# A change to a kernel

A Trainium2 kernel in Tile. Each change is traced through the code before it is run; then its result is given, and at the end why.

## The inputs

The reference program's inputs, by name, type and shape:

~~~text
x: float32 [3327, 256]
adj: float32 [3327, 3327]
L0_gnn_W: float32 [256, 256]
L0_gnn_b: float32 [256]
L0_ffn_Wg: float32 [8, 256]
L0_ffn_bg: float32 [8]
L0_ffn_W1: float32 [8, 1024, 256]
L0_ffn_b1: float32 [8, 1024]
L0_ffn_W2: float32 [8, 256, 1024]
L0_ffn_b2: float32 [8, 256]
L1_gnn_W_proj: float32 [256, 256]
L1_gnn_b_proj: float32 [256]
L1_gnn_W_gcn: float32 [256, 256]
L1_gnn_b_gcn: float32 [256]
L1_ffn_router_w: float32 [8, 256]
L1_ffn_w1: float32 [8, 256, 256]
L1_ffn_b1: float32 [8, 256]
L1_ffn_w2: float32 [8, 256, 256]
L1_ffn_b2: float32 [8, 256]
~~~

## The kernel

This version passes the check below.

~~~python
from contextlib import ExitStack
import concourse.bass as bass
import concourse.tile as tile
from concourse import mybir
from concourse._compat import with_exitstack
from concourse.bass import ds, ts
from concourse.masks import make_identity
F32 = mybir.dt.float32
BF16 = mybir.dt.bfloat16
I32 = mybir.dt.int32
AF = mybir.ActivationFunctionType
ALU = mybir.AluOpType
AX = mybir.AxisListType
PSUM = bass.MemoryType.PSUM
SP = mybir.EngineType.SP
N = 3327
P = 128
NT = 26
NP = NT * P
D = 256
DC = D // P
E = 8
H = 1024
PW = 256
NPAN = NP // PW
NCHUNK = 2
CJ = NT // NCHUNK
RING = 6
PIECE = CJ * PW
TOPK = 700
GROUP = 32
TINY = 1e-30
EPS = 1e-5
K = 2
SB = 256
SG = SB // P
AWAY = 4 * SB
PAIRS_MAX = K * NP // SB
SINGLES = E
WT, ID = D, D + 1
RW = D + 2
SPARE = K * NP
EARLY_PAN = 9
EARLY = 8
LATE_PAIRS = PAIRS_MAX - EARLY
LATE = LATE_PAIRS + SINGLES
YROWS = SPARE + (LATE + E) * SB
FIXED = (4, 6)
def late_order(fixed):
    gap = LATE_PAIRS // fixed
    order = []
    for q in range(LATE_PAIRS):
        order.append(q)
        if (q + 1) % gap == 0 and (q + 1) // gap <= fixed:
            order.append(LATE_PAIRS + (q + 1) // gap - 1)
    return order + list(range(LATE_PAIRS + fixed, LATE))
FREE_PAN = NPAN - RING // NCHUNK
assert K * EARLY_PAN * PW >= E * (SB - 1) + EARLY * SB
PAIRS = [(t, 2) for t in range(0, NT, 2)]
FOURS = [(0, 2)] + [(t, 4) for t in range(2, NT, 4)]
@with_exitstack
def gnn_moe_two_layers(
    ctx: ExitStack,
    tc: tile.TileContext,
    x_in: bass.AP,
    adjT: bass.AP,
    adj: bass.AP,
    g0_w: bass.AP,
    g0_b: bass.AP,
    f0_wgT: bass.AP,
    f0_bg: bass.AP,
    f0_w1T: bass.AP,
    f0_b1: bass.AP,
    f0_w2T: bass.AP,
    f0_b2: bass.AP,
    g1_wp: bass.AP,
    g1_bp: bass.AP,
    g1_wg: bass.AP,
    g1_bg: bass.AP,
    f1_rT: bass.AP,
    f1_w1: bass.AP,
    f1_b1: bass.AP,
    f1_w2: bass.AP,
    f1_b2: bass.AP,
    out: bass.AP,
):
    nc = tc.nc
    const = ctx.enter_context(tc.tile_pool(name="const", bufs=1))
    state = ctx.enter_context(tc.tile_pool(name="state", bufs=1))
    work = ctx.enter_context(tc.tile_pool(name="work", bufs=3))
    dram = ctx.enter_context(tc.tile_pool(name="dram", bufs=1, space=bass.MemoryType.DRAM))
    psh = ctx.enter_context(tc.tile_pool(name="psh", bufs=2, space=PSUM))
    psy = ctx.enter_context(tc.tile_pool(name="psy", bufs=4, space=PSUM))
    pst = ctx.enter_context(tc.tile_pool(name="pst", bufs=2, space=PSUM))
    x = state.tile([P, NT, D], F32, name="x")
    s = state.tile([P, NT, D], F32, name="s")
    ring = [state.tile([P, PIECE], F32, name=f"ring{i}") for i in range(RING)]
    cum = state.tile([P, NT + 1, E], BF16, name="cum")
    for t in range(0, NT, 4):
        n = min(4, NT - t)
        nc.sync.dma_start(out=x[:, t : t + n, :], in_=x_in[:, t : t + n, :])
    ident = const.tile([P, P], F32, name="ident")
    make_identity(nc, ident)
    ones = const.tile([P, 1], F32, name="ones")
    nc.gpsimd.memset(ones, 1.0)
    ones_sq = const.tile([P, P], BF16, name="ones_sq")
    nc.gpsimd.memset(ones_sq, 1.0)
    before = const.tile([P, P], BF16, name="before")
    nc.gpsimd.memset(before, 1.0)
    nc.gpsimd.affine_select(
        out=before,
        in_=before,
        compare_op=ALU.is_gt,
        fill=0.0,
        base=0,
        pattern=[[1, P]],
        channel_multiplier=-1,
    )
    lower = const.tile([P, E, E], F32, name="lower")
    nc.gpsimd.memset(lower, 0.0)
    upto = const.tile([P, E, E], F32, name="upto")
    nc.gpsimd.memset(upto, 0.0)
    for e in range(E):
        if e:
            nc.gpsimd.memset(lower[:, e, 0:e], 1.0)
        nc.gpsimd.memset(upto[:, e, 0 : e + 1], 1.0)
    which = const.tile([P, K, E], F32, name="which")
    for k in range(K):
        nc.gpsimd.memset(which[:, k, :], float(k))
    def counting(name, n, step):
        i = const.tile([P, n], I32, name=name + "_i")
        nc.gpsimd.iota(i, pattern=[[step, n]], base=0, channel_multiplier=0)
        f = const.tile([P, n], F32, name=name)
        nc.vector.tensor_copy(f, i)
        return f
    starts = counting("starts", E, NP)
    blocks = counting("blocks", LATE_PAIRS, 1)
    slots = counting("slots", LATE_PAIRS, SB)
    slots1 = counting("slots1", SINGLES, P)
    rows = counting("rows", NP // SB, SB)
    ids_i = const.tile([P, NT, K], I32, name="ids_i")
    nc.gpsimd.iota(ids_i, pattern=[[K * P, NT], [1, K]], base=0, channel_multiplier=K)
    ids = const.tile([P, NT, K], F32, name="ids")
    nc.vector.tensor_copy(ids, ids_i)
    spare_i = const.tile([P, LATE, SG], I32, name="spare_i")
    nc.gpsimd.iota(spare_i, pattern=[[SB, LATE], [P, SG]], base=SPARE, channel_multiplier=1)
    spare = const.tile([P, LATE, SG], F32, name="spare")
    nc.vector.tensor_copy(spare, spare_i)
    slot_i = const.tile([P, SG], I32, name="slot_i")
    nc.gpsimd.iota(slot_i, pattern=[[P, SG]], base=-AWAY, channel_multiplier=1)
    slot = const.tile([P, SG], F32, name="slot")
    nc.vector.tensor_copy(slot, slot_i)
    early_table = const.tile([P, 2, EARLY], I32, name="early_table")
    done = const.tile([P, E], F32, name="done")
    rows_written, early_rows, outputs, last_product = [], [], [], []
    after = mybir.DependencyInfo(mybir.DependencyClass.Sync, mybir.DependencyReason.DATA)
    def follow(later, earlier):
        for o in earlier:
            tc.add_manual_dep(later.ins, o.ins.name, after, reason="same rows of DRAM")
    def by_feature(name, w, t=None):
        if t is None:
            t = const.tile([P, DC, w.shape[1]], F32, name=name)
        nc.gpsimd.dma_start(out=t, in_=w.rearrange("(c p) n -> p c n", p=P))
        return t
    def on_all_partitions(name, b):
        t = const.tile([P, b.shape[1]], F32, name=name)
        nc.gpsimd.dma_start(out=t, in_=b.partition_broadcast(P))
        return t
    def plain(name, a):
        t = const.tile(list(a.shape), F32, name=name)
        nc.gpsimd.dma_start(out=t, in_=a)
        return t
    proj_sb = by_feature("proj_sb", g0_w)
    gnn_b_sb = on_all_partitions("gnn_b_sb", g0_b[0:1, :])
    f0_bg_sb = on_all_partitions("f0_bg_sb", f0_bg[0:1, :])
    gate = state.tile([P, E, D], F32, name="gate")
    f1_r_sb = by_feature("f1_r_sb", f1_rT)
    gates = []
    def load_gate(g):
        nc.gpsimd.dma_start(
            out=gate.rearrange("p e d -> p (e d)"),
            in_=g.rearrange("e d -> (e d)").unsqueeze(0).partition_broadcast(P),
        )
    g1_bp_sb = plain("g1_bp_sb", g1_bp)
    g1_wg_sb = by_feature("g1_wg_sb", g1_wg)
    last_normalized = []
    def statistics(t0, n):
        st = work.tile([P, n, 6], F32, name="ln_st")
        mv = work.tile([P, n, 2], F32, name="ln_mv")
        for g in range(n):
            nc.vector.bn_stats(out=st[:, g, :], in_=x[:, t0 + g, :])
            nc.vector.bn_aggr(out=mv[:, g, :], in_=st[:, g, :])
        ve = work.tile([P, n], F32, name="ln_ve")
        nc.vector.tensor_scalar(ve, mv[:, :, 1], EPS, None, ALU.add)
        half = work.tile([P, n], I32, name="ln_half")
        nc.vector.tensor_scalar(half, ve.bitcast(I32), 1, None, ALU.logical_shift_right)
        guess = work.tile([P, n], I32, name="ln_guess")
        nc.vector.tensor_scalar(guess, half, -1.0, float(0x5F3759DF), ALU.mult, ALU.add)
        rs = guess.bitcast(F32)
        nw = work.tile([P, n], F32, name="ln_nw")
        for _ in range(3):
            nc.vector.scalar_tensor_tensor(nw, rs, -0.5, rs, ALU.mult, ALU.mult)
            nc.vector.tensor_tensor(nw, nw, ve, ALU.mult)
            nc.vector.scalar_tensor_tensor(rs, nw, 1.5, rs, ALU.add, ALU.mult)
        return mv, rs
    def layernorm(t0, n, stats=None, at=0):
        mv, rs = stats or statistics(t0, n)
        xn = work.tile([P, n, K, RW], F32, name="xn")
        for g in range(n):
            last_normalized[:] = [nc.vector.tensor_scalar(
                xn[:, g, 0, 0:D], x[:, t0 + g, :], mv[:, at + g, 0:1], rs[:, at + g : at + g + 1],
                ALU.subtract, ALU.mult,
            )]
        return xn
    def by_features(xn, n):
        xnT = work.tile([P, DC, n * P], F32, name="xnT", bufs=2)
        pt = pst.tile([P, DC, n * P], F32, name="pt", tag="pt")
        for g in range(n):
            for c in range(DC):
                nc.tensor.transpose(pt[:, c, ts(g, P)], xn[:, g, 0, ts(c, P)], ident)
        nc.scalar.copy(xnT, pt)
        return xnT
    def node_features(i, lhsT, w_sb):
        ps = psy.tile([P, D], F32, name="ps_s", tag="py")
        for c in range(DC):
            nc.tensor.matmul(
                ps, lhsT=lhsT[:, c, :], rhs=w_sb[:, c, :], start=(c == 0), stop=(c == DC - 1)
            )
        return nc.scalar.copy(s[:, i, :], ps)
    def add_relu(x_tile, ps, b_sb):
        t = work.tile([P, D], F32, name="gnn_t", bufs=2)
        nc.vector.tensor_tensor(t, ps, b_sb, ALU.add)
        nc.vector.scalar_tensor_tensor(x_tile, t, 0.0, x_tile, ALU.max, ALU.add)
    def filtered(a):
        nc.vector.scalar_tensor_tensor(a, a, 0.0, a, ALU.max, ALU.mult)
        nc.scalar.activation(a, a, AF.Tanh)
    def piece(pan, k):
        return ring[(pan * NCHUNK + k) % RING].rearrange("p (c w) -> p c w", w=PW)
    last_piece = []
    def load_panel(pan, prepare):
        for k in range(NCHUNK):
            a = piece(pan, k)
            d = nc.sync.dma_start(out=a, in_=adjT[pan, k])
            last_piece[:] = [d]
            prepare(pan, k, a)
    def aggregate(b_sb, prepare, after, loaded=0, count=None):
        for pan in range(NPAN):
            while loaded < min(pan + RING // NCHUNK, NPAN):
                load_panel(loaded, prepare)
                loaded += 1
            chunks = [piece(pan, k) for k in range(NCHUNK)]
            if count:
                count(pan, chunks)
            ps = [psy.tile([P, D], F32, name="ps_g", tag="py") for _ in range(PW // P)]
            for k in range(NCHUNK):
                for it in range(PW // P):
                    for c in range(CJ):
                        j = k * CJ + c
                        nc.tensor.matmul(
                            ps[it],
                            lhsT=chunks[k][:, c, ts(it, P)],
                            rhs=s[:, j, :],
                            start=(j == 0),
                            stop=(j == NT - 1),
                        )
            for it in range(PW // P):
                add_relu(x[:, pan * (PW // P) + it, :], ps[it], b_sb)
            after(pan)
    def rows_of(a, t0, n):
        return a[t0 * P : (t0 + n) * P, :].rearrange("(n p) d -> p n d", p=P)
    def scores(xn, n):
        sc = work.tile([P, n, E], F32, name="rt_sc")
        for g in range(n):
            for e in range(E):
                product = work.tile([P, D], F32, name="rt_product", bufs=1)
                nc.vector.scalar_tensor_tensor(
                    product, xn[:, g, 0, 0:D], 1.0, gate[:, e, :], ALU.mult, ALU.mult,
                    accum_out=sc[:, g, e : e + 1],
                )
        return sc
    def scores_by_product(xnT, n, w_sb):
        pg = pst.tile([P, n, E], F32, name="pg", tag="pt")
        for g in range(n):
            for c in range(DC):
                nc.tensor.matmul(
                    pg[:, g, :],
                    lhsT=xnT[:, c, ts(g, P)],
                    rhs=w_sb[:, c, :],
                    start=(c == 0),
                    stop=(c == DC - 1),
                )
        sc = work.tile([P, n, E], F32, name="rt_sc")
        nc.vector.tensor_copy(sc, pg)
        return sc
    def top_two(sc, n):
        mine = sc.unsqueeze(3).to_broadcast([P, n, E, E])
        others = sc.unsqueeze(2).to_broadcast([P, n, E, E])
        gt = work.tile([P, n, E, E], F32, name="rt_gt", bufs=2)
        eq = work.tile([P, n, E, E], F32, name="rt_eq", bufs=2)
        nc.vector.tensor_tensor(gt, others, mine, ALU.is_gt)
        nc.vector.tensor_tensor(eq, others, mine, ALU.is_equal)
        nc.vector.tensor_tensor(
            eq, eq, lower.unsqueeze(1).to_broadcast([P, n, E, E]), ALU.mult
        )
        nc.vector.tensor_tensor(gt, gt, eq, ALU.add)
        rank = work.tile([P, n, E], F32, name="rt_rank")
        nc.vector.tensor_reduce(rank, gt, AX.X, ALU.add)
        both = work.tile([P, n, E], BF16, name="rt_both")
        nc.vector.tensor_scalar(both, rank, float(K), None, ALU.is_lt)
        sel = work.tile([P, n, K, E], F32, name="rt_sel")
        nc.vector.tensor_tensor(
            sel,
            rank.unsqueeze(2).to_broadcast([P, n, K, E]),
            which.unsqueeze(1).to_broadcast([P, n, K, E]),
            ALU.is_equal,
        )
        return sel, chosen(sel, sc, n), both
    def chosen(sel, values, n):
        m = work.tile([P, n, K, E], F32, name="rt_m")
        nc.vector.tensor_tensor(
            m, sel, values.unsqueeze(2).to_broadcast([P, n, K, E]), ALU.mult
        )
        v = work.tile([P, n, K], F32, name="rt_v")
        nc.vector.tensor_reduce(v, m, AX.X, ALU.add)
        return v
    def weights(sc, xn, n, bias=None):
        if bias is not None:
            nc.vector.tensor_tensor(sc, sc, bias.unsqueeze(1).to_broadcast([P, n, E]), ALU.add)
        sel, top, both = top_two(sc, n)
        d = work.tile([P, n], F32, name="rt_d")
        nc.vector.tensor_tensor(d, top[:, :, 1], top[:, :, 0], ALU.subtract)
        nc.scalar.activation(d, d, AF.Exp)
        w = xn[:, :, :, WT]
        nc.vector.tensor_scalar(w[:, :, 0], d, 1.0, None, ALU.add)
        nc.vector.reciprocal(w[:, :, 0], w[:, :, 0])
        nc.vector.tensor_tensor(w[:, :, 1], w[:, :, 0], d, ALU.mult)
        return sel, both
    routed = []
    def list_waiting():
        while routed:
            list_tokens(*routed.pop(0))
    def list_tokens(xn, sel, both, t0, n, xlist, group):
        nc.gpsimd.tensor_copy(xn[:, :, 1, 0:D], xn[:, :, 0, 0:D])
        nc.gpsimd.tensor_copy(xn[:, :, :, ID], ids[:, t0 : t0 + n, :])
        pr = pst.tile([P, n, E], F32, name="pr", tag="pt")
        for g in range(n):
            i = t0 + g
            nc.tensor.matmul(pr[:, g, :], lhsT=before, rhs=both[:, g, :], start=True, stop=False)
            nc.tensor.matmul(pr[:, g, :], lhsT=ones_sq, rhs=cum[:, i, :], start=False, stop=True)
            nc.vector.tensor_tensor(cum[:, i + 1, :], cum[:, i, :], both[:, g, :], ALU.add)
        row = work.tile([P, n, E], F32, name="rt_row")
        nc.vector.tensor_tensor(
            row, pr, starts.unsqueeze(1).to_broadcast([P, n, E]), ALU.add
        )
        idx = work.tile([P, n * K], I32, name="rt_idx")
        nc.vector.tensor_copy(idx, chosen(sel, row, n).rearrange("p n k -> p (n k)"))
        for g in range(n):
            for k in range(K):
                q = g * K + k
                d = scatter(xlist, idx[:, q : q + 1], xn[:, g, k, :], "rows" + group)
                tc.declare_no_dep(d.ins, group="early" + group, reason="not rows of full blocks")
                rows_written.append(d)
    def scatter(a, index, rows_, group):
        d = nc.gpsimd.indirect_dma_start(
            out=a[:, :],
            out_offset=bass.IndirectOffsetOnAxis(ap=index, axis=0),
            in_=rows_,
            in_offset=None,
        )
        tc.declare_no_dep(d.ins, group=group, reason="all have rows of their own")
        tc.add_to_no_dep_group(group, d.ins)
        return d
    def tokens(routed):
        pc = pst.tile([P, E], F32, name="pc", tag="pt")
        nc.tensor.matmul(pc, lhsT=ones_sq, rhs=cum[:, routed, :], start=True, stop=True)
        cnt = work.tile([P, E], F32, name="pl_cnt", bufs=1)
        nc.vector.tensor_copy(cnt, pc)
        return cnt
    def parts_of(cnt, less, name):
        nr = rows.shape[1]
        lim = work.tile([P, E], F32, name="pl_lim", bufs=1)
        nc.vector.tensor_scalar(lim, cnt, float(-less), None, ALU.add)
        more = work.tile([P, E, nr], F32, name="pl_more", bufs=1)
        nc.vector.tensor_tensor(
            more,
            lim.unsqueeze(2).to_broadcast([P, E, nr]),
            rows.unsqueeze(1).to_broadcast([P, E, nr]),
            ALU.is_gt,
        )
        nb = work.tile([P, E], F32, name=name, bufs=1)
        nc.vector.tensor_reduce(nb, more, AX.X, ALU.add)
        return nb
    def steps(nb, n):
        ee = work.tile([P, E, E], F32, name="pl_ee", bufs=1)
        nc.vector.tensor_tensor(ee, upto, nb.unsqueeze(1).to_broadcast([P, E, E]), ALU.mult)
        end = work.tile([P, E], F32, name="pl_end", bufs=1)
        nc.vector.tensor_reduce(end, ee, AX.X, ALU.add)
        past = work.tile([P, n, E], F32, name="pl_past", bufs=1)
        nc.vector.tensor_tensor(
            past,
            end.unsqueeze(1).to_broadcast([P, n, E]),
            blocks[:, 0:n].unsqueeze(2).to_broadcast([P, n, E]),
            ALU.is_le,
        )
        return end, past
    def taken(out, nb, end, room):
        nc.vector.tensor_tensor(out, nb, end, ALU.subtract)
        nc.vector.tensor_scalar(out, out, float(room), 0.0, ALU.add, ALU.max)
        nc.vector.tensor_tensor(out, out, nb, ALU.min)
    def sums_before(past, v, n, m):
        tmp = work.tile([P, n, m, E], F32, name="pl_tmp", bufs=1)
        nc.vector.tensor_tensor(
            tmp,
            past.unsqueeze(2).to_broadcast([P, n, m, E]),
            v.unsqueeze(1).to_broadcast([P, n, m, E]),
            ALU.mult,
        )
        sums = work.tile([P, n, m], F32, name="pl_sums", bufs=1)
        nc.vector.tensor_reduce(sums, tmp, AX.X, ALU.add)
        return sums
    def plan_early():
        early_rows[:] = rows_written
        nb = parts_of(tokens(EARLY_PAN * PW // P), SB - 1, "pl_nb")
        end, past = steps(nb, EARLY)
        v = work.tile([P, 2, E], F32, name="pl_v", bufs=1)
        nc.vector.memset(v, 1.0)
        nc.vector.tensor_scalar(v[:, 1, :], nb, float(SB), None, ALU.mult)
        sums = sums_before(past, v, EARLY, 2)
        row = work.tile([P, EARLY], F32, name="pl_row", bufs=1)
        nc.vector.tensor_tensor(row, slots[:, 0:EARLY], sums[:, :, 1], ALU.subtract)
        nc.vector.tensor_copy(early_table[:, 0, :], sums[:, :, 0])
        nc.vector.scalar_tensor_tensor(
            early_table[:, 1, :], sums[:, :, 0], float(NP), row, ALU.mult, ALU.add
        )
        taken(done, nb, end, EARLY)
    def plan():
        table = work.tile([P, 2, LATE], I32, name="pl_table", bufs=1)
        own = work.tile([P, LATE, SG], F32, name="pl_own", bufs=1)
        aside = work.tile([P, LATE, SG], F32, name="pl_aside", bufs=1)
        cnt = tokens(NT)
        pairs = parts_of(cnt, P, "pl_nb")
        left = parts_of(cnt, 0, "pl_left")
        nc.vector.tensor_tensor(left, left, pairs, ALU.add)
        nc.vector.tensor_tensor(pairs, pairs, done, ALU.subtract)
        base = work.tile([P, E], F32, name="pl_base", bufs=1)
        nc.vector.tensor_scalar(base, done, float(SB), None, ALU.mult)
        end = places(cnt, pairs, base, SB, slots, LATE_PAIRS, 0, table, own, aside)
        took = work.tile([P, E], F32, name="pl_took", bufs=1)
        taken(took, pairs, end, LATE_PAIRS)
        nc.vector.tensor_tensor(took, took, done, ALU.add)
        nc.vector.tensor_scalar(base, took, float(SB), None, ALU.mult)
        nc.vector.scalar_tensor_tensor(left, took, float(-SG), left, ALU.mult, ALU.add)
        end = places(cnt, left, base, P, slots1, SINGLES, LATE_PAIRS, table, own, aside)
        singles = work.tile([P, 1], I32, name="pl_singles", bufs=1)
        nc.vector.tensor_copy(singles, end[:, E - 1 : E])
        return table, own, aside, singles
    def places(cnt, nb, base, size, starts_, n, at, table, own, aside):
        end, past = steps(nb, n)
        last = work.tile([P, E], F32, name="pl_last", bufs=1)
        nc.vector.tensor_scalar(last, cnt, float(-size), 0.0, ALU.add, ALU.max)
        v = work.tile([P, 3, E], F32, name="pl_v", bufs=1)
        nc.vector.memset(v, 1.0)
        lead = v[:, 1, 0 : E - 1]
        nc.vector.scalar_tensor_tensor(
            lead, nb[:, 0 : E - 1], float(size), base[:, 0 : E - 1], ALU.mult, ALU.add
        )
        nc.vector.tensor_tensor(lead, lead, base[:, 1:E], ALU.subtract)
        nc.vector.tensor_tensor(
            v[:, 2, 0 : E - 1], last[:, 1:E], last[:, 0 : E - 1], ALU.subtract
        )
        sums = sums_before(past, v, n, 3)
        row = work.tile([P, n], F32, name="pl_row", bufs=1)
        nc.vector.scalar_tensor_tensor(
            row, starts_[:, 0:n], base[:, 0:1], sums[:, :, 1], ALU.add, ALU.subtract
        )
        first = work.tile([P, n], F32, name="pl_first", bufs=1)
        nc.vector.scalar_tensor_tensor(
            first, sums[:, :, 2], last[:, 0:1], row, ALU.add, ALU.min
        )
        nc.vector.tensor_tensor(row, row, first, ALU.subtract)
        nc.vector.scalar_tensor_tensor(
            first, sums[:, :, 0], float(NP), first, ALU.mult, ALU.add
        )
        used = work.tile([P, n], F32, name="pl_used", bufs=1)
        nc.vector.tensor_scalar(used, sums[:, :, 0], float(E), None, ALU.is_lt)
        cols = slice(at, at + n)
        nc.vector.tensor_tensor(table[:, 0, cols], sums[:, :, 0], used, ALU.mult)
        nc.vector.tensor_tensor(table[:, 1, cols], first, used, ALU.mult)
        nc.vector.scalar_tensor_tensor(row, used, float(-AWAY), row, ALU.mult, ALU.add)
        own, aside, spare_ = own[:, cols, :], aside[:, cols, :], spare[:, cols, :]
        nc.vector.tensor_tensor(
            own,
            slot.unsqueeze(1).to_broadcast([P, n, SG]),
            row.unsqueeze(2).to_broadcast([P, n, SG]),
            ALU.is_ge,
        )
        nc.vector.tensor_tensor(aside, spare_, own, ALU.mult)
        nc.vector.tensor_tensor(aside, spare_, aside, ALU.subtract)
        return end
    def experts(pool, xlist, ys, group, fixed, n_hidden, func, w1T, b1, w2T, b2):
        hc_n = n_hidden // P
        parts = [("w1", DC * n_hidden), ("xb", SG * RW), ("b1", hc_n), ("w2", hc_n * D), ("b2", D)]
        places = 1 + sum(n for _, n in parts) // PIECE
        where = {}
        at = 0
        for name, n in parts:
            if at // PIECE != (at + n - 1) // PIECE:
                at = (at // PIECE + 1) * PIECE
            where[name] = (at // PIECE, at % PIECE, n)
            at += n
        assert at <= places * PIECE and RING % places == 0
        order = late_order(fixed)
        total = EARLY + len(order)
        loaded, started = [], []
        def col_of(t):
            return t if t < EARLY else order[t - EARLY]
        def groups_of(t):
            return SG if t < EARLY or order[t - EARLY] < LATE_PAIRS else 1
        def load(late):
            if loaded and len(loaded) != EARLY + LATE_PAIRS + fixed:
                with tc.issue_after(loaded[-1][0].ins):
                    load_one(late)
            else:
                load_one(late)
        def load_one(late):
            t = len(loaded)
            table = late[0] if t >= EARLY else early_table
            col, n = col_of(t), groups_of(t)
            base = FREE_PAN * NCHUNK + t * places
            def view(name):
                q, at, n = where[name]
                return ring[(base + q) % RING][:, at : at + n]
            row = nc.values_load(
                table[0:1, 1, col : col + 1], engines=[SP], min_val=0, max_val=E * NP - n * P
            )
            e = nc.values_load(
                table[0:1, 0, col : col + 1], engines=[SP], min_val=0, max_val=E - 1
            )
            xb = view("xb")[:, 0 : n * RW].rearrange("p (g d) -> p g d", g=n)
            d = nc.sync.dma_start(
                out=xb, in_=xlist[ds(row, n * P), :].rearrange("(g p) d -> p g d", p=P)
            )
            follow(d, early_rows if t < EARLY else rows_written)
            if t < EARLY:
                tc.add_to_no_dep_group("early" + group, d.ins)
            w1 = view("w1").rearrange("p (c h) -> p c h", c=DC)
            nc.sync.dma_start(
                out=w1, in_=w1T[ds(e, 1), :, :].rearrange("o (c p) h -> p (o c) h", p=P)
            )
            bb1 = view("b1")
            nc.sync.dma_start(
                out=bb1, in_=b1[:, ds(e, 1), :].rearrange("p o h -> p (o h)")
            )
            w2 = view("w2").rearrange("p (c d) -> p c d", d=D)
            nc.sync.dma_start(
                out=w2, in_=w2T[ds(e, 1), :, :].rearrange("o (c p) d -> p (o c) d", p=P)
            )
            bb2 = view("b2")
            d = nc.sync.dma_start(
                out=bb2,
                in_=b2[ds(e, 1), :].to_broadcast([P, D]),
            )
            loaded.append((d, xb, w1, bb1, w2, bb2))
        def turned(xb, n):
            pt = psh.tile([P, DC, n * P], F32, name="ptb", tag="ph")
            for g in range(n):
                for c in range(DC):
                    nc.tensor.transpose(pt[:, c, ts(g, P)], xb[:, g, ts(c, P)], ident)
            xT = pool.tile([P, DC, SB], F32, name="xT")[:, :, 0 : n * P]
            nc.vector.tensor_copy(xT, pt)
            return xT
        def first(xT, w1, bb1, n):
            hT = pool.tile([P, hc_n, SB], F32, name="hT")[:, :, 0 : n * P]
            for hc in range(hc_n):
                ps = psh.tile([P, n * P], F32, name="ps_h", tag="ph")
                for c in range(DC):
                    nc.tensor.matmul(
                        ps,
                        lhsT=w1[:, c, ts(hc, P)],
                        rhs=xT[:, c, :],
                        start=(c == 0),
                        stop=(c == DC - 1),
                    )
                nc.scalar.activation(hT[:, hc, :], ps, func, bias=bb1[:, hc : hc + 1])
            return hT
        def second(t, late, hT):
            _, xb, _, _, w2, bb2 = loaded[t]
            col, n = col_of(t), groups_of(t)
            index = pool.tile([P, SG], I32, name="index", bufs=3)[:, 0:n]
            if t < EARLY:
                nc.vector.tensor_copy(index, xb[:, :, ID])
            else:
                _, own, aside, _ = late
                index_f = pool.tile([P, SG], F32, name="index_f")[:, 0:n]
                nc.vector.tensor_tensor(index_f, xb[:, :, ID], own[:, col, 0:n], ALU.mult)
                nc.vector.tensor_tensor(index, index_f, aside[:, col, 0:n], ALU.add)
            y = pool.tile([P, SG, D], F32, name="y", bufs=3)
            for g in range(n):
                ps = psy.tile([P, D], F32, name="ps_y", tag="py")
                for hc in range(hc_n):
                    last_product[:] = [nc.tensor.matmul(
                        ps,
                        lhsT=hT[:, hc, ts(g, P)],
                        rhs=w2[:, hc, :],
                        start=(hc == 0),
                        stop=(hc == hc_n - 1),
                    )]
                nc.vector.tensor_tensor(y[:, g, :], ps, bb2, ALU.add)
                nc.vector.tensor_scalar(
                    y[:, g, :], y[:, g, :], xb[:, g, WT : WT + 1], None, ALU.mult
                )
                outputs.append(scatter(ys, index[:, g : g + 1], y[:, g, :], "outputs" + group))
        ready = {}
        def step(late, end=total):
            t = len(started)
            started.append(t)
            while len(loaded) < min(t + RING // places, end):
                load(late)
            if t not in ready:
                ready[t] = turned(loaded[t][1], groups_of(t))
            _, _, w1, bb1, _, _ = loaded[t]
            hT = first(ready.pop(t), w1, bb1, groups_of(t))
            if t + 1 < min(len(loaded), end):
                ready[t + 1] = turned(loaded[t + 1][1], groups_of(t + 1))
            second(t, late, hT)
        def steps_to(late, end):
            while len(started) < end:
                step(late, end)
        def rest(late):
            always = EARLY + LATE_PAIRS + fixed
            n_singles = nc.values_load(late[3][0:1, 0:1], min_val=0, max_val=SINGLES)
            steps_to(late, always)
            with tc.If(n_singles > fixed):
                steps_to(late, total)
            rows_written.clear()
        return load, step, rest
    def add_outputs(yt, ys, t0, n):
        d = nc.sync.dma_start(
            out=yt,
            in_=ys[t0 * P * K : (t0 + n) * P * K, :].rearrange(
                "(n p k) d -> p n (k d)", p=P, k=K
            ),
        )
        follow(d, outputs)
        x_t = x[:, t0 : t0 + n, :]
        for k in range(K):
            nc.vector.tensor_tensor(x_t, x_t, yt[:, :, k * D : (k + 1) * D], ALU.add)
    xlist0 = dram.tile([E * NP, RW], F32, name="xlist0")
    xlist1 = dram.tile([E * NP, RW], F32, name="xlist1")
    ys0 = dram.tile([YROWS, D], F32, name="ys0")
    ys1 = dram.tile([YROWS, D], F32, name="ys1")
    positive = const.tile([P, NPAN, PW // GROUP, NCHUNK], F32, name="positive")
    below = const.tile([P, 1], F32, name="below")
    nc.gpsimd.memset(below, -TINY)
    nc.gpsimd.memset(cum[:, 0, :], 0.0)
    p0 = ctx.enter_context(tc.tile_pool(name="blk", bufs=2))
    def fill(xlist):
        with tc.issue_after(last_piece[0].ins):
            for e in range(E):
                zeros = p0.tile([P, H // P, SB], F32, name="hT").rearrange("p h b -> p (h b)")
                zeros = zeros[:, 0 : SG * RW].rearrange("p (g d) -> p g d", g=SG)
                nc.gpsimd.memset(zeros, 0.0)
                nc.gpsimd.tensor_scalar(
                    zeros[:, :, ID], slot, float(AWAY + SPARE + (LATE + e) * SB), None, ALU.add
                )
                nc.sync.dma_start(
                    out=xlist[e * NP : e * NP + SB, :].rearrange("(g p) d -> p g d", p=P),
                    in_=zeros,
                )
    for t, n in PAIRS:
        xnT = by_features(layernorm(t, n), n)
        for g in range(n):
            last_feature = node_features(t + g, xnT[:, :, ts(g, P)], proj_sb)
    def count(pan, chunks):
        with tc.issue_after(last_feature.ins):
            for k, a in enumerate(chunks):
                for i in range(PW // GROUP):
                    sign = work.tile([P, CJ, GROUP], BF16, name="sign", bufs=1)
                    nc.scalar.activation(
                        sign, a[:, :, ts(i, GROUP)], AF.Sign, bias=below,
                        accum_out=positive[:, pan, i, k : k + 1],
                    )
    load0, step0, rest0 = experts(
        p0, xlist0, ys0, "0", FIXED[0], H, AF.Relu, f0_w1T, f0_b1, f0_w2T, f0_b2
    )
    def after0(pan):
        if pan == 0:
            with tc.issue_after(last_piece[0].ins):
                for name, w in (("gate0", f0_wgT), ("gate1", f1_rT)):
                    g = dram.tile([E, D], F32, name=name)
                    with nc.allow_non_contiguous_dma("a few thousand elements"):
                        nc.sync.dma_start(out=g.rearrange("e d -> d e"), in_=w)
                    gates.append(g)
            load_gate(gates[0])
            fill(xlist0)
        if pan == 1:
            fill(xlist1)
        if FREE_PAN <= pan < NPAN - 1:
            load0(None)
        t, n = PAIRS[pan]
        list_waiting()
        xn = layernorm(t, n)
        sel, both = weights(scores(xn, n), xn, n, f0_bg_sb)
        routed.append((xn, sel, both, t, n, xlist0, "0"))
        if pan == EARLY_PAN:
            plan_early()
    aggregate(gnn_b_sb, lambda pan, k, a: None, after0, count=count)
    step0(None)
    with tc.issue_after(last_product[0].ins):
        list_waiting()
    load_gate(gates[1])
    by_feature(None, g1_wp, proj_sb)
    nc.gpsimd.dma_start(out=gnn_b_sb, in_=g1_bg[0:1, :].partition_broadcast(P))
    ng = NPAN * PW // GROUP
    pc = pst.tile([1, ng * NCHUNK], F32, name="pcr", tag="pt")
    nc.tensor.matmul(
        pc, lhsT=ones, rhs=positive.rearrange("p n i k -> p (n i k)"), start=True, stop=True
    )
    sums = const.tile([1, ng], F32, name="most_sums")
    nc.vector.tensor_reduce(sums, pc.rearrange("o (n k) -> o n k", k=NCHUNK), AX.X, ALU.add)
    most_all = const.tile([1, 1], F32, name="most_all")
    nc.vector.tensor_reduce(most_all, sums, AX.X, ALU.max)
    nc.vector.tensor_scalar(
        most_all, most_all, 0.5, float(NP * GROUP // 2), ALU.mult, ALU.add
    )
    most_int = const.tile([1, 1], I32, name="most_int")
    nc.vector.tensor_copy(most_int, most_all)
    rest0(plan())
    ahead = RING // NCHUNK - 1
    normal = []
    def turned_pairs():
        for i, (t0, n0) in enumerate(FOURS):
            yt = ring[RING - 1 - i % NCHUNK][:, 0 : n0 * K * D]
            yt = yt.rearrange("p (n d) -> p n d", n=n0)
            with ExitStack() as queue:
                if normal:
                    queue.enter_context(tc.issue_after(normal[-1].ins))
                add_outputs(yt, ys0, t0, n0)
                stats = statistics(t0, n0)
                for at in range(0, n0, 2):
                    xnT = by_features(layernorm(t0 + at, 2, stats, at), 2)
                    if at + 2 == n0:
                        normal.append(last_normalized[0])
                    yield t0 + at, xnT
    def second_features(t, xnT):
        n = 2
        h2T = work.tile([P, DC, n * P], F32, name="h2T", bufs=2)
        for oc in range(DC):
            ps = psh.tile([P, n * P], F32, name="ps_p", tag="ph")
            for c in range(DC):
                nc.tensor.matmul(
                    ps,
                    lhsT=proj_sb[:, c, ts(oc, P)],
                    rhs=xnT[:, c, :],
                    start=(c == 0),
                    stop=(c == DC - 1),
                )
            nc.scalar.activation(h2T[:, oc, :], ps, AF.Tanh, bias=g1_bp_sb[:, oc : oc + 1])
        for g in range(n):
            node_features(t + g, h2T[:, :, ts(g, P)], g1_wg_sb)
    waiting = []
    for pair in turned_pairs():
        waiting.append(pair)
        if len(waiting) > 1:
            second_features(*waiting.pop(0))
    second_features(*waiting.pop(0))
    def filter_chunk(pan, k, a):
        nc.vector.tensor_scalar(a, a, 0.0, None, ALU.max)
        nc.scalar.activation(a, a, AF.Square)
        nc.scalar.activation(a, a, AF.Tanh)
    def filter_behind(pan, k, a):
        with tc.issue_after(normal[-2 if pan == 0 and k == 0 else -1].ins):
            nc.vector.tensor_scalar(a, a, 0.0, None, ALU.max)
            for q in range(4):
                part = a.rearrange("p c w -> p (c w)")[:, ts(q, PIECE // 4)]
                nc.scalar.activation(part, part, AF.Square)
                nc.scalar.activation(part, part, AF.Tanh)
    outputs.clear()
    for pan in range(ahead):
        load_panel(pan, filter_behind)
    def after1(pan):
        t, n = PAIRS[pan]
        list_waiting()
        xn = layernorm(t, n)
        sc = scores(xn, n) if pan < NPAN - 1 else scores_by_product(by_features(xn, n), n, f1_r_sb)
        sel, both = weights(sc, xn, n)
        routed.append((xn, sel, both, t, n, xlist1, "1"))
        x_t = x[:, t : t + n, :]
        nc.gpsimd.tensor_tensor(x_t, x_t, xn[:, :, 0, 0:D], ALU.add)
        if pan == EARLY_PAN:
            plan_early()
    def after1_but_last(pan):
        if pan < NPAN - 1:
            after1(pan)
        else:
            list_waiting()
    most_reg = nc.values_load(most_int[0:1, 0:1], min_val=0, max_val=NP * GROUP)
    with tc.If(most_reg > TOPK) as many:
        with tc.tile_pool(name="topk", bufs=1) as tk:
            topk_rows(tc, tk, ring, psy, pst, adj, s, x, gnn_b_sb, ident, filtered, add_relu)
        for pan in range(NPAN):
            after1_but_last(pan)
    with many.Else():
        aggregate(gnn_b_sb, filter_chunk, after1_but_last, loaded=ahead)
    load1, step1, rest1 = experts(
        p0, xlist1, ys1, "1", FIXED[1], D, AF.Gelu, f1_w1, f1_b1, f1_w2, f1_b2
    )
    for _ in range(EARLY // 2):
        load1(None)
    step1(None)
    step1(None)
    with tc.issue_after(last_product[0].ins):
        after1(NPAN - 1)
    step1(None)
    with tc.issue_after(last_product[0].ins):
        list_waiting()
    rest1(plan())
    for i, (t, n) in enumerate(FOURS):
        yt = ring[i % RING][:, 0 : n * K * D].rearrange("p (n d) -> p n d", n=n)
        add_outputs(yt, ys1, t, n)
        nc.scalar.dma_start(out=rows_of(out, t, n), in_=x[:, t : t + n, :])
def topk_rows(tc, pool, places, psy, pst, adj, s, x, b_sb, ident, filtered, add_relu):
    nc = tc.nc
    f, junk, eq, iota = places[:4]
    iota_i = junk.bitcast(I32)
    nc.gpsimd.iota(iota_i, pattern=[[1, NP]], base=0, channel_multiplier=0)
    nc.vector.tensor_copy(iota, iota_i)
    with tc.For_i(0, NT, 1) as i:
        nc.sync.dma_start(out=f, in_=adj[ts(i, P), :])
        filtered(f)
        thr = pool.tile([P, 1], I32, name="thr")
        nc.vector.memset(thr, 0)
        cand = pool.tile([P, 1], I32, name="cand")
        cnt = pool.tile([P, 1], F32, name="cnt_k")
        enough = pool.tile([P, 1], I32, name="enough")
        for bit in range(29, -1, -1):
            nc.vector.tensor_scalar(cand, thr, 1 << bit, None, ALU.bitwise_or)
            nc.vector.tensor_scalar(
                junk, f, cand.bitcast(F32), None, ALU.is_ge, ALU.add, accum_out=cnt
            )
            nc.vector.tensor_scalar(enough, cnt, float(TOPK), None, ALU.is_ge)
            nc.vector.scalar_tensor_tensor(
                thr, enough, bit, thr, ALU.logical_shift_left, ALU.bitwise_or
            )
        thr_f = thr.bitcast(F32)
        room = pool.tile([P, 1], F32, name="room")
        nc.vector.tensor_scalar(junk, f, thr_f, None, ALU.is_gt, ALU.add, accum_out=cnt)
        nc.vector.tensor_scalar(room, cnt, -1.0, float(TOPK), ALU.mult, ALU.add)
        nc.vector.tensor_scalar(eq, f, thr_f, None, ALU.is_equal)
        lim = pool.tile([P, 1], F32, name="lim")
        nc.vector.memset(lim, 0.0)
        cand_l = pool.tile([P, 1], F32, name="cand_l")
        fits = pool.tile([P, 1], F32, name="fits")
        for bit in range(11, -1, -1):
            nc.vector.tensor_scalar(cand_l, lim, float(1 << bit), None, ALU.add)
            nc.vector.scalar_tensor_tensor(
                junk, iota, cand_l, eq, ALU.is_lt, ALU.mult, accum_out=cnt
            )
            nc.vector.tensor_tensor(fits, cnt, room, ALU.is_le)
            nc.vector.scalar_tensor_tensor(
                lim, fits, float(1 << bit), lim, ALU.mult, ALU.add
            )
        nc.vector.scalar_tensor_tensor(eq, iota, lim, eq, ALU.is_lt, ALU.mult)
        nc.vector.scalar_tensor_tensor(eq, f, thr_f, eq, ALU.is_gt, ALU.add)
        nc.vector.tensor_tensor(f, f, eq, ALU.mult)
        fT = places[1].rearrange("p (g q) -> p g q", q=P)
        for j in range(0, NT, 2):
            pt = pst.tile([P, 2, P], F32, name="ptk", tag="pt")
            for g in range(2):
                nc.tensor.transpose(pt[:, g, :], f[:, ts(j + g, P)], ident)
            nc.scalar.copy(fT[:, j : j + 2, :], pt)
        ps = psy.tile([P, D], F32, name="ps_k", tag="py")
        for j in range(NT):
            nc.tensor.matmul(
                ps, lhsT=fT[:, j, :], rhs=s[:, j, :], start=(j == 0), stop=(j == NT - 1)
            )
        add_relu(x[:, ds(i, 1), :].rearrange("p a d -> p (a d)"), ps, b_sb)
def kernel(
    x,
    adj,
    L0_gnn_W,
    L0_gnn_b,
    L0_ffn_Wg,
    L0_ffn_bg,
    L0_ffn_W1,
    L0_ffn_b1,
    L0_ffn_W2,
    L0_ffn_b2,
    L1_gnn_W_proj,
    L1_gnn_b_proj,
    L1_gnn_W_gcn,
    L1_gnn_b_gcn,
    L1_ffn_router_w,
    L1_ffn_w1,
    L1_ffn_b1,
    L1_ffn_w2,
    L1_ffn_b2,
):
    import concourse.bacc as bacc
    import numpy as np
    from concourse.bass_utils import run_bass_kernel_spmd
    def columns(b, n):
        b = np.asarray(b)
        return np.moveaxis(b.reshape(*b.shape[:-1], n, P), -1, 0)
    xp = np.zeros((NP, D), np.asarray(x).dtype)
    xp[:N] = x
    ap = np.zeros((NP, NP), np.asarray(adj).dtype)
    ap[:N, :N] = adj
    arrays = {
        "x": xp.reshape(NT, P, D).transpose(1, 0, 2),
        "adjT": ap.T.reshape(NCHUNK, CJ, P, NPAN, PW).transpose(3, 0, 2, 1, 4),
        "adj": ap,
        "g0_w": np.asarray(L0_gnn_W),
        "g0_b": np.asarray(L0_gnn_b).reshape(1, D),
        "f0_wgT": np.asarray(L0_ffn_Wg).T,
        "f0_bg": np.asarray(L0_ffn_bg).reshape(1, E),
        "f0_w1T": np.asarray(L0_ffn_W1).transpose(0, 2, 1),
        "f0_b1": columns(L0_ffn_b1, H // P),
        "f0_w2T": np.asarray(L0_ffn_W2).transpose(0, 2, 1),
        "f0_b2": np.asarray(L0_ffn_b2),
        "g1_wp": np.asarray(L1_gnn_W_proj),
        "g1_bp": columns(L1_gnn_b_proj, DC),
        "g1_wg": np.asarray(L1_gnn_W_gcn),
        "g1_bg": np.asarray(L1_gnn_b_gcn).reshape(1, D),
        "f1_rT": np.asarray(L1_ffn_router_w).T,
        "f1_w1": np.asarray(L1_ffn_w1),
        "f1_b1": columns(L1_ffn_b1, DC),
        "f1_w2": np.asarray(L1_ffn_w2),
        "f1_b2": np.asarray(L1_ffn_b2),
    }
    nc = bacc.Bacc("TRN2", target_bir_lowering=False, num_devices=1)
    feeds, args = {}, []
    for name, a in arrays.items():
        a = np.ascontiguousarray(a)
        feeds[f"in_{name}"] = a
        args.append(
            nc.dram_tensor(
                f"in_{name}", a.shape, mybir.dt.from_np(a.dtype), kind="ExternalInput"
            ).ap()
        )
    args.append(nc.dram_tensor("out_x", (NP, D), F32, kind="ExternalOutput").ap())
    with tile.TileContext(nc) as tc:
        gnn_moe_two_layers(tc, *args)
    r = run_bass_kernel_spmd(nc, [feeds], core_ids=[0])
    return r.results[0]["out_x"][:N]
~~~

## The check

Each version is built for the chip and then run in the instruction-level simulator with its race detector on. The run must end, and the outputs must be finite and agree with the reference within bounds. A version can fail by a data race, a semaphore race, a deadlock, NaN or inf, wrong values, a read of memory that it has not written, or a refusal by the build. The simulator fills memory that was never written with NaN and refuses most reads of bytes that still belong to an earlier tile. Tile gives a tile its slot at its first write; tiles of one tag take their slots in the order in which the code first writes them, while other ready work may be reordered; a deadlock over slots is found when the kernel is built. The race detector takes semaphore waits and drains, with what follows from them, as order. Queue order serves between TensorE's matmuls and transposes, except in the row-tile case below; on another engine it does not order a compute instruction's write after an earlier compute instruction's read, whatever the distance. It also counts as data races, when nothing orders them, two engines on one PSUM bank and 32-partition quadrant, reads included; two matmuls from different row tiles of one tiling mode into one bank and quadrant; and two Pool instructions in which different Q7 cores both read or both write the same 16 partitions, the cores being counted from each operand's start partition. A wait on an engine's compute instruction covers its earlier compute instructions. Most reads of SBUF or PSUM bytes last written under another tensor's name are refused, padding included.

## Change 1, to the kernel above

~~~diff
--- before.py
+++ after.py
@@ -517,7 +517,7 @@
         def groups_of(t):
             return SG if t < EARLY or order[t - EARLY] < LATE_PAIRS else 1
         def load(late):
-            if loaded and len(loaded) != EARLY + LATE_PAIRS + fixed:
+            if loaded and any(i is loaded[-1][0].ins for i in nc.cur_bb.bb.instructions):
                 with tc.issue_after(loaded[-1][0].ins):
                     load_one(late)
             else:
@@ -633,7 +633,7 @@
             with tc.If(n_singles > fixed):
                 steps_to(late, total)
             rows_written.clear()
-        return load, step, rest
+        return load, step, rest, loaded
     def add_outputs(yt, ys, t0, n):
         d = nc.sync.dma_start(
             out=yt,
@@ -680,7 +680,7 @@
                         sign, a[:, :, ts(i, GROUP)], AF.Sign, bias=below,
                         accum_out=positive[:, pan, i, k : k + 1],
                     )
-    load0, step0, rest0 = experts(
+    load0, step0, rest0, _ = experts(
         p0, xlist0, ys0, "0", FIXED[0], H, AF.Relu, f0_w1T, f0_b1, f0_w2T, f0_b2
     )
     def after0(pan):
@@ -705,6 +705,7 @@
         if pan == EARLY_PAN:
             plan_early()
     aggregate(gnn_b_sb, lambda pan, k, a: None, after0, count=count)
+    step0(None)
     step0(None)
     with tc.issue_after(last_product[0].ins):
         list_waiting()
@@ -778,6 +779,9 @@
     outputs.clear()
     for pan in range(ahead):
         load_panel(pan, filter_behind)
+    load1, step1, rest1, loaded1 = experts(
+        p0, xlist1, ys1, "1", FIXED[1], D, AF.Gelu, f1_w1, f1_b1, f1_w2, f1_b2
+    )
     def after1(pan):
         t, n = PAIRS[pan]
         list_waiting()
@@ -789,6 +793,9 @@
         nc.gpsimd.tensor_tensor(x_t, x_t, xn[:, :, 0, 0:D], ALU.add)
         if pan == EARLY_PAN:
             plan_early()
+        if FREE_PAN <= pan < NPAN - 1:
+            for _ in range(NCHUNK):
+                load1(None)
     def after1_but_last(pan):
         if pan < NPAN - 1:
             after1(pan)
@@ -801,12 +808,8 @@
         for pan in range(NPAN):
             after1_but_last(pan)
     with many.Else():
+        loaded1.clear()
         aggregate(gnn_b_sb, filter_chunk, after1_but_last, loaded=ahead)
-    load1, step1, rest1 = experts(
-        p0, xlist1, ys1, "1", FIXED[1], D, AF.Gelu, f1_w1, f1_b1, f1_w2, f1_b2
-    )
-    for _ in range(EARLY // 2):
-        load1(None)
     step1(None)
     step1(None)
     with tc.issue_after(last_product[0].ins):
~~~

### Trace

1. Hunks in order.
- `load`: the guard for `tc.issue_after` now asks whether the last loaded DMA lies in the current basic block. Touches only the SP issue order.
- `experts` also returns the Python list `loaded`.
- The layer-0 call unpacks a fourth value.
- A second `step0(None)` before `list_waiting()`: touches ring slots, `psh`, `psy`, tags `xT`, `hT`, `y`, `index`, `ys0`, `early_table`.
- The layer-1 `experts` call moves above `after1`; it only defines closures.
- `after1` issues two `load1(None)` for `FREE_PAN <= pan < NPAN - 1`: SP DMAs into `ring`, reads of `early_table` and `xlist1`.
- `loaded1.clear()` at the start of the Else branch.
- The four `load1(None)` after the If/Else are removed.

2. Constants. NPAN = 13, FREE_PAN = 13 − 3 = 10, PIECE = 13·256 = 3328. Layer 0: parts 2048 + 516 + 8 + 2048 + 256 = 4876, so `places` = 2. Layer 1: 512 + 516 + 2 + 512 + 256 = 1798, so `places` = 1. LATE_PAIRS = 26 − 8 = 18.

3. Second `step0`. The first step has t = 0 and loads up to `min(0 + 3, end)` = 3 blocks. The second has t = 1 and loads block 3: base = 20 + 6 = 26, slots 26 % 6 = 2 and 3, the slots of block 0. Block 0's last reader, `second(0)`, is already traced, so the tile history orders the overwrite. Does it need `late`? Block 3 < EARLY = 8, so `table = early_table` and `index` comes from `xb[:, :, ID]`; `late` is not dereferenced. `rest0` counts from `len(started)` = 2 and runs on to `always` = 8 + 18 + 4 = 30, so no block is skipped or repeated.

4. Slots held over that step. `ready[2]` holds one `xT` slot of two when `rest0` begins; step 2 pops it, and `turned(3)` takes the other slot, last read by `first` of step 1. The pending `routed` entry of pan 12 holds `xn`, `rt_sel`, `rt_both` from `work`, tags that `step` never allocates. The early loads `follow(d, early_rows)`, the list fixed at pan 9. No cycle over slots forms.

5. New loads in the Else branch. Do they hit a panel still in use? Panel p sits in slots 2p % 6 and (2p+1) % 6: panel 10 in 2, 3; panel 11 in 4, 5; panel 12 in 0, 1. The loop `while loaded < min(pan + 3, NPAN)` has loaded all 13 panels at the start of pan 10. After pan 10, blocks t = 0, 1 go to (20+0) % 6 = 2 and 3, panel 10's slots, whose matmuls are traced before `after(pan)`. After pan 11, t = 2, 3 go to 4 and 5, panel 11's. Panel 12 in 0, 1 is untouched until `step1` loads t = 4, 5 after the branch. Every overwrite follows its last read in trace order.

6. New loads in the If branch. `topk_rows` uses `places[:4]` and ends before the `after1_but_last` loop, so slots 2 to 5 are free at pans 10 and 11. `plan_early()` at pan 9 writes `early_table` and sets `early_rows` before the first load.

7. `loaded1` across branches. The If trace leaves four entries; `clear()` empties the same list object the closures use, so the Else trace again gives t = 0..3 with the same views. After the branch, `step1` finds four entries naming slots 2 to 5, filled in either branch. `started` is untouched. The first load after the branch sees its predecessor in another block and skips `issue_after`; the same holds at block `always` inside `tc.If(n_singles > fixed)`, which the old count test covered. The code behind `nc.cur_bb.bb.instructions` is not printed; a false result only drops an issue-order edge.

8. Lists shared between the two branch traces. `routed` is drained by `list_waiting()` at pan 12 of each branch. `rows_written` is emptied only at the end of `rest`: `rest0` clears it, then the If trace appends its scatters for pans 0..11, 12 · 2 · 2 = 48 entries. Nothing clears it at `many.Else()`. At pan 9 of the Else trace, `early_rows[:] = rows_written` takes those 48 plus 36 of the Else branch (pans 0..8, listed by `list_waiting()` up to pan 9).

9. What the moved load does with that list. At pan 10 of the Else trace, `follow(d, early_rows if t < EARLY else rows_written)` calls `tc.add_manual_dep(later.ins, o.ins.name, after, ...)` with class `Sync` for all 84 entries. For 48 of them the target is a GpSimd scatter in the If body, and `d` is now in the Else body. In the passing version `d` stood after both branches, where the block as a whole had finished before it. Now an instruction in one branch is told to wait on instructions of its sibling, which never execute on the path that holds `d`.

10. Can that wait be met? An If/Else is scheduled as a unit and only one body runs. If the edge became a semaphore wait in the Else body, no increment from the If body's scatters would arrive; the Trainium skill, "Debugging Trainium Hangs", names an unsatisfiable set of waits as a cause of hangs. How the builder treats an edge between sibling blocks is not printed: it may drop it, resolve it to the block boundary, or reject it. The printed lines show only that 48 edges point where no execution can reach.

11. If those edges are dropped, is the load still ordered? The 36 Else scatters are in `early_rows` and in the same body, so the rows of full blocks are waited for. Are there eight full blocks? The assert gives 2·9·256 = 4608 ≥ 8·255 + 8·256 = 4088. Scatters of pans 9 to 11 are exempted by `declare_no_dep(..., group="early" + group)` and write rows `starts + count`, past the full blocks counted at `cum[:, 18, :]`. In the If trace the 36 targets are all in the load's own body.

12. No tile is added, so space is unchanged; all moved DMAs are plain fp32 copies on SP into SBUF, and `values_load` reads `early_table` after its write at pan 9.

13. Weighing. Ring slots, indices and list state close in steps 3 to 7 and 11, leaving no race or wrong value. The one open access is the Else-branch `xb` DMA with `Sync` edges to 48 If-branch scatters. Those edges are not backed by data: the data it needs is ordered by the 36 same-body entries, and post-branch consumers already carry edges to scatters of both bodies, only one of which runs. A failure would need unseen builder behaviour, as a refusal or a hang. The forecast is a pass; the riskiest new access is that DMA from `xlist1`, closed by `follow(d, early_rows if t < EARLY else rows_written)`.

Verdict before the run: it passes the check (chance of passing: 62 in 100).

### Result

The version deadlocked.

~~~text
DeadlockException: Deadlock detected!
  line 945, in kernel: with tile.TileContext(nc) as tc:
~~~

## Trying a fix

Steps 8 to 10 found the likely fault. The message, raised at line 945 where TileContext schedules, names no instruction. The 48 If-body edges in `early_rows` likely leave an Else load waiting inside its own If/Else unit. The Else body needs its own list; later loads need both.

~~~diff
--- before.py
+++ after.py
@@ -810,5 +810,9 @@
     with many.Else():
         loaded1.clear()
+        if_rows = rows_written[:]
+        rows_written.clear()
         aggregate(gnn_b_sb, filter_chunk, after1_but_last, loaded=ahead)
+    rows_written.extend(if_rows)
+    early_rows.extend(if_rows)
     step1(None)
     step1(None)
~~~

Each Else load now follows only the 36 scatters of its own body, while loads after the branch again follow the same sets as before, 84 early entries and 96 once both bodies are listed. No tile or slot is added. The message names no instruction, so the second `step0` or the block test in `load` may still hold another deadlock; the sibling edges remain the strongest candidate. Chance of passing: 70 in 100.

The patched version passed the check.

The pass confirms that the Else loads' edges to If-body scatters caused the deadlock; how the builder handles such an edge remains inferred, and the patched version was not run on a chip. The patch cures the fault and gives up no part of the change. The two `extend` lines were not tested alone. "96 once both bodies are listed" fits `rows_written` straight after the branch; late loads follow 100, with pan 12's four scatters.

## Why change 1 failed

An instruction in one arm of an If/Else must not carry a `Sync` edge to an instruction of the sibling arm, because only one arm executes and the named instruction never runs on the path that holds the waiting one. An edge from code behind the whole If/Else may name instructions of either arm. Before the change, all layer-1 loads stood behind the whole If/Else, so a list that held both arms' scatters was harmless there.

On a chip. The build stops while the instructions are being ordered, so no program exists and nothing reaches a chip.

The trace in hindsight. Steps 8 to 10 hold and reached the fault. Step 13 discarded it with "A failure would need unseen builder behaviour", but the reverse is the safer reading. The printed `after` has class `Sync`, so the edge stands as written, and it was the pass that needed the builder to drop it.

Step 13 also leaned on "post-branch consumers already carry edges to scatters of both bodies". Step 9 had already stated the difference: those consumers stand after the whole If/Else, while the moved loads stand inside the sibling arm. The line named as closing the risk, `follow(d, early_rows if t < EARLY else rows_written)`, is the one that creates the edges. Step 11 examined only the case "If those edges are dropped". The change's own `loaded1.clear()` showed that a list shared by the arms may need resetting between them, and `rows_written` got no such reset. The patched version adds that reset and passes with the second `step0(None)` and the new test in `load` still in place.

To carry over. When code that adds manual `Sync` dependencies from a Python list moves into the arms of an If/Else, list what each shared list holds as the second arm is traced. An edge to an instruction of the sibling arm is not excused by similar edges from code placed after the branch.
